# A change to a kernel

A Trainium2 kernel in raw Bass for eight cores. Each change is traced through the code before it is run; then its result is given, and at the end why.

## The inputs

The reference program's inputs, by name, type and shape, before any split over the cores:

~~~text
x: float32 [16, 64, 256]
ctx_1024: float32 [16, 64, 128]
fside_BxSx2_0: float32 [16, 64, 2]
mask_BxS2_bf1: bool [16, 64]
L0_attn_wq: float32 [256, 256]
L0_attn_bq: float32 [256]
L0_attn_wk: float32 [256, 256]
L0_attn_bk: float32 [256]
L0_attn_wv: float32 [256, 256]
L0_attn_bv: float32 [256]
L0_attn_wo: float32 [256, 256]
L0_attn_bo: float32 [256]
L0_xattn_Wq: float32 [256, 256]
L0_xattn_Wkv: float32 [128, 512]
L0_xattn_Wout: float32 [256, 256]
L0_xattn_bout: float32 [256]
L0_ffn_w_router: float32 [256, 128]
L0_ffn_w_gate: float32 [256, 1024]
L0_ffn_w_up: float32 [256, 1024]
L0_ffn_w_down: float32 [128, 256]
L0_ffn_amplitudes: float32 [128, 8, 2]
L0_ffn_expert_scale: float32 [128]
L0_ffn_shared_w_gate: float32 [256, 256]
L0_ffn_shared_w_up: float32 [256, 256]
L0_ffn_shared_w_down: float32 [256, 256]
L1_attn_w_qkv: float32 [256, 6144]
L1_attn_w_o: float32 [2048, 256]
L1_xattn_Wq: float32 [256, 2048]
L1_xattn_Wk: float32 [128, 1024]
L1_xattn_Wv: float32 [128, 1024]
L1_xattn_Wo: float32 [2048, 256]
L1_ffn_gate_w: float32 [16, 256]
L1_ffn_W1: float32 [16, 176, 256]
L1_ffn_W2: float32 [16, 256, 176]
L1_ffn_W3: float32 [16, 176, 256]
L1_ffn_Ws1: float32 [352, 256]
L1_ffn_Ws2: float32 [256, 352]
L1_ffn_Ws3: float32 [352, 256]
~~~

## The kernel

This version passes the check below. Parts that the changes do not touch are left out, as marked.

~~~python
from contextlib import ExitStack
import concourse.bass as bass
from concourse import mybir
F32 = mybir.dt.float32
F32R = mybir.dt.float32r
BF16 = mybir.dt.bfloat16
I32 = mybir.dt.int32
U32 = mybir.dt.uint32
U8 = mybir.dt.uint8
U16 = mybir.dt.uint16
ALU = mybir.AluOpType
ACT = mybir.ActivationFunctionType
AX_X = mybir.AxisListType.X
P = 128
B, S, D = 16, 64, 256
CORES = 8
NB = B // CORES
T = NB * S
KC = D // P
EPS_LN, EPS_MIX = 1e-5, 1e-8
HEADS_D, KV_E = 16, 8
K_MIX, E_MIX, TOPK, E_MOE = 8, 128, 4, 16
HID_F, SHARED_F = 176, 352
GROUP = 4
GROUPS_D = GROUPS_E = HEADS_D // GROUP
UNITS_F = SHARED_F + E_MOE * HID_F
CHUNKS_F = -(-UNITS_F // P)
WIDE_F = 2 * HID_F
BLOCKS_F = UNITS_F // WIDE_F
ENDS_F = [(b + 1) * WIDE_F // P if b < BLOCKS_F - 1 else CHUNKS_F for b in range(BLOCKS_F)]
CHUNKS_OF = [end - start for start, end in zip([0] + ENDS_F, ENDS_F)]
HIDDEN_F = 2 * KC * WIDE_F
PI = 3.141592653589793
TWO_PI_A = 6.28125
TWO_PI_B = 2 * PI - TWO_PI_A
PI_BELOW = 3.1415925
ROUND = 12582912.0
NO_LOGIT, PICKED = -3e38, 3e38
NO_SCORE = -1.0
CONST = {}
# ... lines 41 to 45 left out
CONST_WORDS = _at
PIECES = {}
def _place(region, at, names_words):
    for name, words in names_words:
        PIECES[name] = (region, at, words)
        at += words
    return at
# ... lines 53 to 59 left out
REGIONS = {"low": max(_low_end, _e_end), "mid": max(_mid_end, _f_mid), "own": _f_end}
SECOND = {f"d{g}": f"f{g + 1}" for g in range(GROUPS_D)} | dict(zip(("a_q", "a_k", "a_vo", "b_kv"), (f"f{b}" for b in range(5, BLOCKS_F))))
class Narrow:
    def __init__(self, name, width):
        self.name, self.width = name, width
        self.variants = 32 // width
        self.heads = D // width
        self.pairs = self.heads // 2
        self.steps = KC * self.variants // 2
    def chunk(self, n):
        return n * KC // self.steps
    def parts(self, n):
        return [(b, gp) for b in range(NB) if self.steps == KC or b == n % NB for gp in range(2)]
    def blocks(self, n):
        per = self.variants // 2
        return [(b, (self.chunk(n) * 2 + gp) * per * 2 + vp * 2) for b, gp in self.parts(n) for vp in range(per)]
HA, HB = Narrow("a", 16), Narrow("b", 8)
SCORE_BANK = {"a": (5, 2), "b": (4, 5, 0, 1)}
AV_BANKS = {"a": (3, 7), "b": (2, 7)}
ATTN_T_BANKS = {"a": (4, 6), "b": (3, 6)}
WIDE_C = ("c_shared", "c_g0", "c_u0", "c_g1", "c_u1")
SPLITS = ([(name, GROUP, D, 0) for name in WIDE_C] + [(f"d{g}", GROUP, 1024, 768) for g in range(GROUPS_D)]
          + [(f"e{g}", GROUP, 512, 256) for g in range(GROUPS_E)] + [(f"f{b}", CHUNKS_OF[b] - 1, D, 0) for b in range(BLOCKS_F)])
SPLIT_D = len(WIDE_C)
SPLIT_E = SPLIT_D + GROUPS_D
SPLIT_F = SPLIT_E + GROUPS_E
SPLIT_BUFS = 3
BUFS_F = 3
REST_PARTS = ((0, 2 * WIDE_F), (2 * WIDE_F, 3 * WIDE_F), (3 * WIDE_F, 4 * WIDE_F))
REST_ON_POOL = [(True, True, True)] * BUFS_F + [(False, False, False)] * (BLOCKS_F - BUFS_F)
BUSY_START, BUSY = 9, 6
SCORES_E, PROBS_T_E, VALUES_E = (4, 0), (5, 2), (6, 3)
def decoder(nc, A, out):
    ctx = ExitStack()
    with ctx:
        def sb(name, shape, dt=F32):
            return ctx.enter_context(nc.sbuf_tensor(name, shape, dt))
        def sem(name):
            return ctx.enter_context(nc.semaphore(name))
        ps = ctx.enter_context(nc.psum_tensor("ps", [P, 8, 512], F32))
        with nc.sbuf_tensor("f_hi", [P, BUFS_F, HIDDEN_F], F32R) as f_hi, nc.sbuf_tensor("f_lo", [P, BUFS_F, HIDDEN_F], F32R) as f_lo:
            pass
        region = {name: sb("w_" + name, [P, words]) for name, words in REGIONS.items()}
        x, normed, nT = sb("x_sb", [P, D]), sb("normed", [P, D]), sb("nT", [P, KC, T])
        x_hi, x_lo, ident_r = sb("x_hi", [P, D], F32R), sb("x_lo", [P, D], F32R), sb("ident_r", [P, P], F32R)
        const = sb("const", [P, CONST_WORDS])
        bias_rows, k_bias = sb("bias_rows", [P, 2, D]), sb("k_bias", [P, KC, 2])
        mask_u8 = sb("mask_u8", [P, T], U8)
        seq_ones, seq_ones_r = sb("seq_ones", [P, NB, P]), sb("seq_ones_r", [P, NB, P], F32R)
        w_hi, w_lo = (sb(name, [P, SPLIT_BUFS, GROUP, D], F32R) for name in ("w_hi", "w_lo"))
        g1_hi, g1_lo = (sb(name, [P, GROUP, D], F32R) for name in ("g1_hi", "g1_lo"))
        stats, mean_var = sb("stats", [P, 6]), sb("mean_var", [P, 2])
        var, rstd, minus_half = sb("var", [P, 1]), sb("rstd", [P, 1]), sb("minus_half", [P, 1])
        mix, mix_sum, amp_sq = sb("mix", [P, K_MIX]), sb("mix_sum", [P, 2]), sb("amp_sq", [P, K_MIX, 2])
        mask_bias, any_key = sb("mask_bias", [P, T]), sb("any_key", [P, 1])
        warm, busy = sb("warm", [P, 1]), sb("busy", [P, 512], BF16)
        areas = ExitStack()
        def ar(name, shape, dt=F32):
            return areas.enter_context(nc.sbuf_tensor(name, shape, dt))
        attn, attnT = ar("attn", [P, D]), ar("attnT", [P, KC, T])
        angle, turn, sines = ar("angle", [P, 2, 8]), ar("turn", [P, 2, 8]), ar("sines", [P, 2, P])
        tables = ar("tables", [P, 2, T])
        q_diag = ar("q_diag", [P, KC, NB, 4, S])
        nT_twice, ctx_twice = ar("nT_twice", [P, KC, NB, 2 * S]), ar("ctx_twice", [P, NB, 2 * S])
        k_var = {"a": ar("k_var_a", [P, KC, 2, T]), "b": ar("k_var_b", [P, KC, 4, T])}
        v_diag = {h.name: ar("v_diag_" + h.name, [P, NB, h.pairs, 2, h.width + 1]) for h in (HA, HB)}
        rot, rot_sw, k_rot = ar("rot", [P, KC, T]), ar("rot_sw", [P, KC, T]), ar("k_rot", [P, KC, T])
        kx, kx_sw = ar("kx", [P, KC, T]), ar("kx_sw", [P, KC, T])
        smax, srec = ar("smax", [P, 4, 8]), ar("srec", [P, KC, 16])
        e, eT = ar("e", [P, 4, 512]), ar("eT", [P, 4, 512])
        areas.close()
        logits, top8, left = ar("logits", [P, E_MIX + 4]), ar("top8", [P, 8]), ar("left", [P, E_MIX + 4])
        r_exp, r_pick, pickT = ar("r_exp", [P, E_MIX]), ar("r_pick", [P, E_MIX]), ar("pickT", [P, T])
        z_all, z_top, z_rec, coef = ar("z_all", [P, 1]), ar("z_top", [P, 1]), ar("z_rec", [P, 1]), ar("coef", [P, K_MIX])
        c_silu, c_t1 = ar("c_silu", [P, 2, 512]), ar("c_t1", [P, 2, 512])
        sh_silu, sh, shT = ar("sh_silu", [P, 256]), ar("sh", [P, 256]), ar("shT", [P, 2, T])
        basis, basisT = ar("basis", [P, P]), ar("basisT", [P, T])
        nT_hi, nT_lo = ar("nT_hi", [P, KC, T], F32R), ar("nT_lo", [P, KC, T], F32R)
        c_w_hi, c_w_lo = (ar(name, [P, GROUP, D], F32R) for name in ("c_w_hi", "c_w_lo"))
        areas.close()
        dq, dk = ar("dq", [P, GROUP, NB, S]), ar("dk", [P, GROUP, NB, S])
        d_p, d_max, d_sum = ar("d_p", [P, 2, GROUP, S]), ar("d_max", [P, 2, GROUP]), ar("d_sum", [P, 2, GROUP])
        d_v_sb, d_val = ar("d_v_sb", [P, GROUP, NB, S]), ar("d_val", [P, GROUP, NB, S])
        d_p_hi, d_p_lo = ar("d_p_hi", [P, GROUP, S], F32R), ar("d_p_lo", [P, GROUP, S], F32R)
        d_v_hi, d_v_lo = ar("d_v_hi", [P, 2, GROUP, T], F32R), ar("d_v_lo", [P, 2, GROUP, T], F32R)
        e_k, e_v = ar("e_k", [P, KV_E, T]), ar("e_v", [P, KV_E, P])
        eq, e_p = ar("eq", [P, 2, 2, NB, 2 * S]), ar("e_p", [P, GROUPS_E, 2, NB, S])
        e_max, e_sum = ar("e_max", [P, 2, 2, NB]), ar("e_sum", [P, 2, 2, NB])
        e_pT = ar("e_pT", [P, 2, 2, 2 * S])
        ea_hi, ea_lo = ar("ea_hi", [P, 2, GROUP, NB, S], F32R), ar("ea_lo", [P, 2, GROUP, NB, S], F32R)
        areas.close()
        f_silu, f_g = ar("f_silu", [P, 2, WIDE_F]), ar("f_g", [P, CHUNKS_F * P])
        f_n_hi, f_n_lo = ar("f_n_hi", [P, KC, T], F32R), ar("f_n_lo", [P, KC, T], F32R)
        f_g_hi, f_g_lo = ar("f_g_hi", [P, 2, 2 * T], F32R), ar("f_g_lo", [P, 2, 2 * T], F32R)
        f_gT = ar("f_gT", [P, 2, T])
        g_score, g_mask, g_pick = ar("g_score", [P, E_MOE]), ar("g_mask", [P, E_MOE + 4]), ar("g_pick", [P, E_MOE])
        g_top, g_rank, g_cmp, g_eq = ar("g_top", [P, 4]), ar("g_rank", [P, 4]), ar("g_cmp", [P, 4, 4]), ar("g_eq", [P, 4, 4])
        g_top8, g_left = ar("g_top8", [P, 8]), ar("g_left", [P, E_MOE + 4])
        g_sum, g_rec = ar("g_sum", [P, 1]), ar("g_rec", [P, 1])
        comb = ar("comb", [P, E_MOE])
        areas.close()
        x_in, const_in, bias_in, late_in, any_done = sem("x_in"), sem("const_in"), sem("bias_in"), sem("late_in"), sem("any_done")
        w_in = {name: sem("in_" + name + ("_" + SECOND[name] if name in SECOND else "")) for name in PIECES if name not in SECOND.values()}
        stored = sem("stored")
        nT_hi_done, nT_lo_done = sem("nT_hi_done"), sem("nT_lo_done")
        w_hi_done, w_lo_done, attnT0_done, attnT1_done = (
            sem(n) for n in ("w_hi_done", "w_lo_done", "attnT0_done", "attnT1_done"))
        ve_chain = sem("ve_chain")
        var_done, rstd_done = sem("var_done"), sem("rstd_done")
        busy_set, zeroed, pool_x, k_bias_done = sem("busy_set"), sem("zeroed"), sem("pool_x"), sem("k_bias_done")
        normed_done, ln_tr, nT0_done, nT1_done, y_full, x_kept = (
            sem(n) for n in ("normed_done", "ln_tr", "nT0_done", "nT1_done", "y_full", "x_kept"))
        angles, sined, trig_tr, trig_out = sem("angles"), sem("sined"), sem("trig_tr"), sem("trig_out")
        a_q, a_k, a_v = sem("a_q"), sem("a_k"), sem("a_v")
        nT_twiced, ctx_twiced = sem("nT_twiced"), sem("ctx_twiced")
        bk_mm, bv_mm, bk_scaled, bk_sum, b_q, b_scaled = (
            sem(n) for n in ("bk_mm", "bv_mm", "bk_scaled", "bk_sum", "b_q", "b_scaled"))
        hs = {h.name: {k: sem(f"{h.name}_{k}") for k in
                       ("qdiag_ve", "qdiag_other", "kvar", "vdiag_ve", "vdiag_act", "score", "sub", "exp", "tr",
                        "eT", "av", "attn", "attn_tr")} for h in (HA, HB)}
        (c_logit, c_router_out, c_sub, c_exp, c_pick, c_pickT, c_coef, c_gate, c_up, c_sh, c_silued,
         c_shsilu, c_shm, c_shT, c_shT_out, c_basis, c_basisT, c_basisT_out, mix_done) = (
            sem("c_" + n) for n in ("logit", "router_out", "sub", "exp", "pick", "pickT", "coef", "gate", "up",
                                    "sh", "silued", "shsilu", "shm", "shT", "shT_out", "basis", "basisT",
                                    "basisT_out", "mix_done"))
        (d_q, d_k, d_q_out, d_k_out, d_score, d_sub, d_exp, d_pd, d_csum, d_scaled, d_v, d_v_out, d_vd, d_o) = (
            sem("d_" + n) for n in ("q", "k", "q_out", "k_out", "score", "sub", "exp", "pd", "csum", "scaled", "v", "v_out", "vd", "o"))
        (e_kv, e_kv_out, e_q, e_q_out, e_score, e_sub, e_exp, e_pd, e_tr, e_pT_out, e_av, e_hi, e_lo, e_o) = (
            sem("e_" + n) for n in ("kv", "kv_out", "q", "q_out", "score", "sub", "exp", "pd", "tr", "pT_out", "av",
                                    "hi", "lo", "o"))
        (f_gate, f_sig, f_hid_hi, f_rest_pool, f_rest_ve, f_n_lo_done, f_n_kept, f_h1, f_h3, f_silued, f_gated, f_padded, f_tr,
         f_ghi, f_glo, f_down) = (
            sem("f_" + n) for n in ("gate", "sig", "hid_hi", "rest_pool", "rest_ve", "n_lo_done", "n_kept", "h1", "h3", "silued",
                                    "gated", "padded", "tr", "ghi", "glo", "down"))
        def cst(name):
            lo, hi = CONST[name]
            return const[:, lo:hi]
        def w(name, lo, hi):
            reg, at, _ = PIECES[name]
            return region[reg][:, at + lo:at + hi]
        def landing(name):
            return (w_in[name], 16) if name in w_in else (w_in[next(first for first in SECOND if SECOND[first] == name)], 32)
        def split_src(n):
            name, chunks, step, first = SPLITS[n]
            at = HIDDEN_F + D if n >= SPLIT_F else 0
            return w(name, at, at + chunks * step).rearrange("p (c s) -> p c s", s=step)[:, :, first:first + D]
        def split_buffer(n, lasting, of_c):
            if SPLIT_BUFS <= n < SPLIT_D:
                return of_c[n - SPLIT_BUFS][:]
            return lasting[:, (n if n < SPLIT_BUFS else n - SPLIT_D) % SPLIT_BUFS, 0:SPLITS[n][1], :]
        def split_hi(n):
            return split_buffer(n, w_hi, (g1_hi, c_w_hi))
        def split_lo(n):
            return split_buffer(n, w_lo, (g1_lo, c_w_lo))
        ident = cst("ident")
        ctxT = w("ctx", 0, T)
        y = ps[:, 1, 0:D]
        def bcast(ap, shape):
            return ap.unsqueeze(len(ap.shape)).to_broadcast(shape)
        def bias_col(n, c):
            return cst("bias_col")[:, n * KC + c:n * KC + c + 1]
        def quad(g):
            return slice(32 * g, 32 * g + 32)
        def seq(b):
            return slice(S * b, S * b + S)
        def rests_done(n, c):
            return sum(chunks for _, chunks, _, _ in SPLITS[:n]) + c + 1
        def products_done(n):
            if n < SPLIT_BUFS:
                return ((c_sh, 1), (c_gate, 1), (c_up, 2))[n]
            for first, groups, done, blk in ((SPLIT_D, GROUPS_D, d_o, 3), (SPLIT_E, GROUPS_E, e_o, 4), (SPLIT_F, BLOCKS_F, f_down, 5)):
                if n < first + groups:
                    return (y_full, blk + 1) if n == first + groups - 1 else (done, n - first + 1)
        def hidden_rest_done(b, part):
            on_pool = REST_ON_POOL[b][part]
            units = [on == on_pool for parts in REST_ON_POOL[:b] for on in parts] + [on == on_pool for on in REST_ON_POOL[b][:part + 1]]
            return (f_rest_pool if on_pool else f_rest_ve), sum(units)
        def hidden_rest(engine, b, part):
            lo, hi = REST_PARTS[part]
            if b < BUFS_F and part == 0:
                engine.wait_ge(e_q, b + 2)
            engine.wait_ge(f_hid_hi, 2 * b + (1 if part == 0 else 2))
            done, n = hidden_rest_done(b, part)
            engine.tensor_tensor(f_lo[:, b % BUFS_F, lo:hi], w(f"f{b}", lo, hi), f_hi[:, b % BUFS_F, lo:hi], ALU.subtract).then_inc(done, 1)
            engine.wait_ge(done, n)
        block = ctx.enter_context(nc.Block())
        @block.sync
        def _(sp):
            def load(name):
                _, _, words = PIECES[name]
                sp.dma_start(w(name, 0, words), A["w_" + name]).then_inc(landing(name)[0], 16)
            sp.dma_start(x[:], A["x"]).then_inc(x_in, 16)
            sp.dma_start(const[:], A["const"]).then_inc(const_in, 16)
            for name in ("a_q", "a_k", "a_vo", "ctx", "b_kv"):
                load(name)
            sp.dma_start(bias_rows[:], A["bias_rows"].to_broadcast([P, 2, D])).then_inc(bias_in, 16)
            for name in ("b_q", "b_o", "c_router", "c_shared", "c_g0", "c_u0", "c_g1", "c_u1", "c_down"):
                load(name)
            sp.dma_start(mask_u8[:], A["mask"]).then_inc(late_in, 16)
            for g in range(GROUPS_D):
                load(f"d{g}")
            for name in ("f_gate", "f0"):
                load(name)
            sp.wait_ge(y_full, 3)
            for name in ["e_k", "e_v"] + [f"e{g}" for g in range(GROUPS_E)]:
                load(name)
            sp.wait_ge(y_full, 4)
            for b in range(1, BLOCKS_F):
                load(f"f{b}")
            sp.wait_ge(x_kept, 9)
            sp.dma_start(out, x[:]).then_inc(stored, 16)
            sp.wait_ge(stored, 16)
        @block.tensor
        def _(pe):
            def mm(o, lhsT, rhs, start, stop):
                return pe.matmul(o, lhsT, rhs, start=start, stop=stop, skip_group_check=True)
            def model_width(o, operands, first_of=None):
                for k in range(KC):
                    if first_of is not None:
                        pe.wait_ge((nT0_done, nT1_done)[k], first_of + 1)
                    last = mm(o, *operands(k), k == 0, k == KC - 1)
                return last
            def residual(blk, first=True):
                if blk < 2:
                    pe.wait_ge(pool_x, blk + 1)
                    mm(y, ident, x[:], first, False)
                elif blk == 2:
                    pe.wait_ge(x_kept, 2)
                    mm(y, ident, x[:], first, False)
                else:
                    pe.wait_ge(x_kept, 2 * blk - 2)
                    mm(y, ident_r[:], x_hi[:], first, False)
                    mm(y, ident_r[:], x_lo[:], False, False)
            def output(n, c, hi, lo, last, first=False):
                w_h, w_l = split_hi(n)[:, c, :], split_lo(n)[:, c, :]
                mm(y, hi, w_h, first, False)
                mm(y, lo, w_h, False, False)
                pe.wait_ge(w_lo_done, rests_done(n, c))
                return mm(y, hi, w_l, False, last)
            def keep_busy(n):
                for _ in range(n):
                    mm(ps[:, 0, :], busy[:, 0:P], busy[:], True, True)
            def normed_transposes(blk):
                for k in range(KC):
                    pe.wait_ge(normed_done, KC * blk + k + 1)
                    pe.transpose(ps[:, 7 * k, 0:P], normed[:, k * P:(k + 1) * P], ident).then_inc(ln_tr, 1)
            def narrow_scores(h, n):
                z = hs[h.name]
                bank, width = SCORE_BANK[h.name][n], h.variants * S
                c = h.chunk(n)
                for i, (b, gp) in enumerate(h.parts(n)):
                    last = mm(ps[:, bank, i * width:(i + 1) * width],
                              q_diag[:, c, b, 2 * gp:2 * gp + 2, :].rearrange("p g q -> p (g q)"),
                              k_var[h.name][:, c, :, seq(b)], True, True)
                last.then_inc(z["score"], 1)
            def probs_transposes(h, n):
                z = hs[h.name]
                pe.wait_ge(z["exp"], n + 1)
                for i in range(4):
                    last = pe.transpose(ps[:, SCORE_BANK[h.name][n], i * P:(i + 1) * P], e[:, n, i * P:(i + 1) * P], ident)
                last.then_inc(z["tr"], 1)
            def narrow_values(h, n):
                z, width = hs[h.name], 2 * (h.width + 1)
                pe.wait_ge(z["eT"], n + 1)
                for i, (b, first) in enumerate(h.blocks(n)):
                    for g2 in range(2):
                        p = first + g2
                        at = p % (h.pairs // KC) * width
                        last = mm(ps[seq(b), AV_BANKS[h.name][h.chunk(n)], at:at + width],
                                  eT[:, n, i * P + g2 * S:i * P + (g2 + 1) * S],
                                  v_diag[h.name][:, b, p].rearrange("p v d -> p (v d)"), True, True)
                last.then_inc(z["av"], 1)
            def narrow_output(h, wo, lo, blk):
                z = hs[h.name]
                residual(blk)
                for c in range(KC):
                    pe.wait_ge(z["attn"], c + 1)
                    pe.transpose(ps[:, ATTN_T_BANKS[h.name][c], 0:P], attn[:, c * P:(c + 1) * P], ident).then_inc(z["attn_tr"], 1)
                pe.wait_ge(w_in[wo], 16)
                for c in range(KC):
                    pe.wait_ge((attnT0_done, attnT1_done)[c], blk + 1)
                    last = mm(y, attnT[:, c, :], w(wo, lo + c * D, lo + (c + 1) * D), False, c == KC - 1)
                last.then_inc(y_full, 1)
            pe.wait_ge(busy_set, 1)
            keep_busy(BUSY_START)
            pe.wait_ge(const_in, 16)
            normed_transposes(0)
            for piece, bank, apart, done in (("a_q", 2, 1, a_q), ("a_k", 4, 2, a_k)):
                pe.wait_ge(w_in[piece], 16)
                for c in range(KC):
                    model_width(ps[:, bank + apart * c, 0:P], lambda k: (
                        w(piece, k * D + c * P, k * D + (c + 1) * P), nT[:, k, :]),
                        0 if piece == "a_q" and c == 0 else None).then_inc(done, 1)
            pe.wait_ge(sined, 1)
            for i in range(2):
                last = pe.transpose(ps[:, 7, i * P:(i + 1) * P], sines[:, i, :], ident)
            last.then_inc(trig_tr, 1)
            za = hs["a"]
            for c in range(KC):
                pe.wait_ge(za["qdiag_ve"], 3 * c + 3)
                pe.wait_ge(za["qdiag_other"], c + 1)
                pe.wait_ge(za["kvar"], 2 * c + 2)
                narrow_scores(HA, c)
            pe.wait_ge(w_in["a_vo"], 16)
            pe.wait_ge(nT_twiced, 1)
            for b in range(NB):
                last = model_width(ps[:, 1, b * D:(b + 1) * D], lambda k: (nT_twice[:, k, b, :], w("a_vo", k * D, (k + 1) * D)))
            last.then_inc(a_v, 1)
            probs_transposes(HA, 0)
            pe.wait_ge(w_in["ctx"], 16)
            pe.wait_ge(w_in["b_kv"], 16)
            for i in range(2 * KC):
                last = mm(ps[:, 0, i * P:(i + 1) * P], w("b_kv", i * P, (i + 1) * P), ctxT, True, True)
            last.then_inc(bk_mm, 1)
            probs_transposes(HA, 1)
            pe.wait_ge(za["vdiag_ve"], 1)
            pe.wait_ge(za["vdiag_act"], 1)
            pe.wait_ge(trig_out, 1)
            for n in range(HA.steps):
                narrow_values(HA, n)
            narrow_output(HA, "a_vo", KC * D, 0)
            pe.wait_ge(ctx_twiced, 1)
            for b in range(NB):
                last = mm(ps[:, 5, b * D:(b + 1) * D], ctx_twice[:, b, :], w("b_kv", 2 * D, 3 * D), True, True)
            last.then_inc(bv_mm, 1)
            pe.wait_ge(bk_scaled, 2)
            keep_busy(BUSY // 2)
            normed_transposes(1)
            pe.wait_ge(w_in["b_q"], 16)
            for c in range(KC):
                for bank, at in ((2 + 4 * c, 0), (3 + 4 * c, KC * D)):
                    model_width(ps[:, bank, 0:P], lambda k: (
                        w("b_q", at + k * D + c * P, at + k * D + (c + 1) * P), nT[:, k, :]),
                        1 if c == at == 0 else None).then_inc(b_q, 1)
            zb = hs["b"]
            pe.wait_ge(zb["kvar"], 1)
            pe.wait_ge(zb["qdiag_ve"], 3)
            pe.wait_ge(zb["qdiag_other"], 1)
            narrow_scores(HB, 0)
            pe.wait_ge(zb["vdiag_ve"], 1)
            pe.wait_ge(zb["vdiag_act"], 1)
            narrow_scores(HB, 1)
            pe.wait_ge(zb["qdiag_ve"], 6)
            pe.wait_ge(zb["qdiag_other"], 2)
            narrow_scores(HB, 2)
            probs_transposes(HB, 0)
            pe.wait_ge(x_kept, 1)
            narrow_scores(HB, 3)
            probs_transposes(HB, 1)
            narrow_values(HB, 0)
            probs_transposes(HB, 2)
            narrow_values(HB, 1)
            probs_transposes(HB, 3)
            narrow_values(HB, 2)
            narrow_values(HB, 3)
            narrow_output(HB, "b_o", 0, 1)
            keep_busy(BUSY)
            normed_transposes(2)
            pe.wait_ge(w_in["c_router"], 16)
            model_width(ps[:, 2, 0:E_MIX], lambda k: (nT[:, k, :], w("c_router", k * E_MIX, (k + 1) * E_MIX)), 2).then_inc(c_logit, 1)
            def wide(bank, name, done, lo=0, hi=512, at=0):
                n = WIDE_C.index(name)
                o, w_h, w_l = ps[:, bank, at:at + hi - lo], *(t(n).rearrange("p c s -> p (c s)") for t in (split_hi, split_lo))
                pe.wait_ge(w_hi_done, n + 1)
                for k in range(KC):
                    mm(o, nT_hi[:, k, :], w_h[:, k * 512 + lo:k * 512 + hi], k == 0, False)
                pe.wait_ge(nT_lo_done, 1)
                for k in range(KC):
                    mm(o, nT_lo[:, k, :], w_h[:, k * 512 + lo:k * 512 + hi], False, False)
                for k in range(KC):
                    pe.wait_ge(w_lo_done, rests_done(n, (k * 512 + hi) // D - 1))
                    last = mm(o, nT_hi[:, k, :], w_l[:, k * 512 + lo:k * 512 + hi], False, k == KC - 1)
                if done:
                    last.then_inc(done, 1)
            pe.wait_ge(nT_hi_done, 1)
            wide(3, "c_shared", c_sh)
            wide(4, "c_g0", c_gate)
            pe.wait_ge(c_pick, 1)
            pe.wait_ge(c_router_out, 1)
            pe.transpose(ps[:, 2, 0:T], r_pick[:], ident).then_inc(c_pickT, 1)
            wide(6, "c_u0", c_up, 0, 256)
            pe.wait_ge(c_router_out, 2)
            pe.wait_ge(mix_done, 1)
            mm(ps[:, 2, 0:K_MIX], pickT[:], mix[:], True, True).then_inc(c_coef, 1)
            wide(0, "c_u0", c_up, 256, 512)
            wide(5, "c_g1", c_gate)
            wide(7, "c_u1", c_up, 0, 256)
            pe.wait_ge(c_silued, 1)
            wide(4, "c_u1", c_up, 256, 512)
            pe.wait_ge(w_in["c_down"], 16)
            pe.wait_ge(c_shm, 1)
            for j in range(2):
                last = pe.transpose(ps[:, 3, j * P:(j + 1) * P], sh[:, j * P:(j + 1) * P], ident)
            last.then_inc(c_shT, 1)
            residual(2)
            pe.wait_ge(c_shT_out, 1)
            for j in range(2):
                mm(y, shT[:, j, :], w("c_down", j * D, (j + 1) * D), False, False)
            pe.wait_ge(c_basis, 1)
            pe.transpose(ps[:, 2, 0:T], basis[:], ident).then_inc(c_basisT, 1)
            pe.wait_ge(c_basisT_out, 1)
            mm(y, basisT[:], w("c_down", 2 * D, 3 * D), False, True).then_inc(y_full, 1)
            keep_busy(BUSY)
            normed_transposes(3)
            def project_d(g, bank, part, done):
                for h in range(GROUP):
                    last = model_width(ps[:, bank, h * T:(h + 1) * T], lambda k: (
                        w(f"d{g}", h * 1024 + (part * KC + k) * P, h * 1024 + (part * KC + k + 1) * P), nT[:, k, :]),
                        3 if g == part == h == 0 else None)
                last.then_inc(done, 1)
            def column_sums_d(g):
                pe.wait_ge(d_pd, g + 1)
                if g:
                    pe.wait_ge(d_scaled, g)
                for b in range(NB):
                    cols = ps[:, 5, b * GROUP * S:(b + 1) * GROUP * S]
                    mm(cols, seq_ones_r[:, b, :], d_p_hi[:].rearrange("p h k -> p (h k)"), True, False)
                    last = mm(cols, seq_ones_r[:, b, :], d_p_lo[:].rearrange("p h k -> p (h k)"), False, True)
                last.then_inc(d_csum, 1)
            def output_d(g, heads=range(GROUP)):
                pe.wait_ge(w_hi_done, SPLIT_D + g + 1)
                for h in heads:
                    if h % 2 == 0:
                        pe.wait_ge(d_vd, 2 * g + h // 2 + 1)
                    final = g == GROUPS_D - 1 and h == GROUP - 1
                    last = output(SPLIT_D + g, h, d_v_hi[:, g % 2, h], d_v_lo[:, g % 2, h], final, g == 0 and h == 0)
                if heads[-1] == GROUP - 1:
                    last.then_inc(y_full if final else d_o, 1)
            def keys_for_e(i):
                pe.wait_ge(w_in["e_k"], 16)
                pe.wait_ge(d_q_out, GROUPS_D)
                pe.wait_ge(d_k_out, GROUPS_D)
                for j in range(GROUP):
                    kv = i * GROUP + j
                    last = mm(ps[:, 2 + i, j * T:(j + 1) * T], w("e_k", kv * P, (kv + 1) * P), ctxT, True, True)
                last.then_inc(e_kv, 1)
            def values_for_e():
                pe.wait_ge(w_in["e_v"], 16)
                pe.wait_ge(d_sub, GROUPS_D)
                pe.wait_ge(d_v_out, GROUPS_D - 1)
                for i in range(2):
                    mm(ps[:, 4 + 2 * i, :], ctxT, w("e_v", i * 512, (i + 1) * 512), True, True).then_inc(e_kv, 1)
            def scores_d(g):
                pe.wait_ge(d_q_out, g + 1)
                pe.wait_ge(d_k_out, g + 1)
                if g:
                    pe.wait_ge(d_sub, g)
                for h in range(GROUP):
                    for b in range(NB):
                        last = mm(ps[seq(b), 4, h * S:(h + 1) * S], dq[:, h, b, :], dk[:, h, b, :], True, True)
                last.then_inc(d_score, 1)
            def values_d(g):
                if g >= 2:
                    pe.wait_ge(d_v_out, g - 1)
                project_d(g, 6 + g % 2, 2, d_v)
            for g in range(GROUPS_D):
                pe.wait_ge(w_in[f"d{g}"], 16)
                if g:
                    pe.wait_ge(d_q_out, g)
                project_d(g, 2, 0, d_q)
                if g:
                    pe.wait_ge(d_k_out, g)
                project_d(g, 3, 1, d_k)
                if g:
                    column_sums_d(g - 1)
                if g < GROUPS_D - 1:
                    values_d(g)
                    scores_d(g)
                    if 0 < g < GROUPS_D - 2:
                        output_d(g - 1)
                else:
                    output_d(g - 2, range(GROUP // 2))
                    scores_d(g)
                    values_d(g)
            output_d(GROUPS_D - 3, range(GROUP // 2, GROUP))
            keys_for_e(0)
            residual(3, False)
            column_sums_d(GROUPS_D - 1)
            keys_for_e(1)
            output_d(GROUPS_D - 2)
            output_d(GROUPS_D - 1)
            values_for_e()
            normed_transposes(4)
            def queries_e(g):
                pe.wait_ge(w_in[f"e{g}"], 16)
                pe.wait_ge(e_kv_out, g + 1 if g < 2 else 4)
                if g >= 2:
                    pe.wait_ge(e_q_out, g - 1)
                for h in range(GROUP):
                    last = model_width(ps[:, 2 + g % 2, h * T:(h + 1) * T], lambda k: (
                        w(f"e{g}", h * 512 + k * P, h * 512 + (k + 1) * P), nT[:, k, :]),
                        4 if g == h == 0 else None)
                last.then_inc(e_q, 1)
            def scores_e(g):
                pe.wait_ge(e_q_out, g + 1)
                pe.wait_ge(e_kv_out, 4)
                if g >= 2:
                    pe.wait_ge(e_sub, 2 * g - 3)
                for j in range(2):
                    for b in range(NB):
                        last = mm(ps[:, SCORES_E[g % 2], (j * NB + b) * T:(j * NB + b + 1) * T], eq[:, g % 2, j, b, :],
                                  e_k[:, g * 2 + j, :], True, True)
                last.then_inc(e_score, 1)
            def probs_e(g):
                pe.wait_ge(e_pd, g + 1)
                if g == 1:
                    pe.wait_ge(e_q_out, 3)
                if g >= 2:
                    pe.wait_ge(e_pT_out, g - 1)
                for j in range(2):
                    last = pe.transpose(ps[:, PROBS_T_E[g % 2], j * P:(j + 1) * P], e_p[:, g, j].rearrange("p b k -> p (b k)"), ident)
                last.then_inc(e_tr, 1)
            def values_e(g):
                pe.wait_ge(e_pT_out, g + 1)
                if g == 1:
                    pe.wait_ge(e_q_out, 4)
                    pe.wait_ge(e_sub, 5)
                if g >= 2:
                    pe.wait_ge(e_hi, g - 1)
                    pe.wait_ge(e_lo, 2 * g - 2)
                for b in range(NB):
                    for j in range(2):
                        last = mm(ps[:, VALUES_E[g % 2] + b, 2 * j * S:(2 * j + 2) * S], e_v[seq(b), g * 2 + j, :],
                                  e_pT[seq(b), g % 2, j, :], True, True)
                last.then_inc(e_av, 1)
            def output_e(g, heads=range(GROUP)):
                pe.wait_ge(w_hi_done, SPLIT_E + g + 1)
                pe.wait_ge(e_hi, g + 1)
                for h in heads:
                    if h % 2 == 0:
                        pe.wait_ge(e_lo, 2 * g + h // 2 + 1)
                    final = g == GROUPS_E - 1 and h == GROUP - 1
                    hi, lo = (t[:, g % 2, h].rearrange("p b q -> p (b q)") for t in (ea_hi, ea_lo))
                    last = output(SPLIT_E + g, h, hi, lo, final)
                if heads[-1] == GROUP - 1:
                    last.then_inc(y_full if final else e_o, 1)
            queries_e(0)
            queries_e(1)
            scores_e(0)
            scores_e(1)
            queries_e(2)
            queries_e(3)
            probs_e(0)
            scores_e(2)
            values_e(0)
            probs_e(1)
            scores_e(3)
            residual(4)
            values_e(1)
            output_e(0, range(GROUP // 2))
            probs_e(2)
            output_e(0, range(GROUP // 2, GROUP))
            values_e(2)
            output_e(1, range(GROUP // 2))
            probs_e(3)
            output_e(1, range(GROUP // 2, GROUP))
            values_e(3)
            output_e(2)
            output_e(3)
            keep_busy(BUSY)
            normed_transposes(5)
            def hidden_f(b, part, bank, done):
                buf, at = b % BUFS_F, part * KC * WIDE_F
                h = ps[:, bank + b % 2, 0:WIDE_F]
                if b >= 2:
                    pe.wait_ge(f_silued if part == 0 else f_gated, b - 1)
# ... lines 626 to 640 left out
            def gate_f():
                pe.wait_ge(w_in["f_gate"], 16)
                pe.wait_ge(f_n_kept, 2)
                model_width(ps[:, 0, 2 * P:2 * P + E_MOE], lambda k: (nT[:, k, :], w("f_gate", k * E_MOE, (k + 1) * E_MOE))).then_inc(f_gate, 1)
            def transposes_f(b):
                pe.wait_ge(f_gated, b + 1)
                if b == BLOCKS_F - 1:
                    pe.wait_ge(f_padded, 1)
                if b >= 2:
                    pe.wait_ge(f_ghi, b - 1)
                    pe.wait_ge(f_glo, b - 1)
                for i in range(CHUNKS_OF[b]):
                    c = ENDS_F[b] - CHUNKS_OF[b] + i
                    last = pe.transpose(ps[:, 6 + b % 2, i * T:(i + 1) * T], f_g[:, c * P:(c + 1) * P], ident)
                last.then_inc(f_tr, 1)
# ... lines 656 to 688 left out
        def _(act):
            def copy(dst, src):
                return act.activation(dst, src, ACT.Copy)
            def keep_input(blk):
                act.wait_ge(normed_done, KC * (blk + 1))
                copy(x[:] if blk < 3 else x_hi[:], y).then_inc(x_kept, 1)
            def normed_T(blk):
                act.wait_ge(ln_tr, KC * (blk + 1))
                copy(nT[:, 1, :], ps[:, 7, 0:P]).then_inc(nT1_done, 1)
                if blk:
                    keep_input(blk)
            def round_weights(n):
                act.wait_ge(*landing(SPLITS[n][0]))
                if n >= SPLIT_D:
                    act.wait_ge(*products_done(n - (SPLIT_D if n < SPLIT_D + SPLIT_BUFS else SPLIT_BUFS)))
                copy(split_hi(n), split_src(n)).then_inc(w_hi_done, 1)
            def narrow_exp(h, n):
                z = hs[h.name]
                act.wait_ge(z["sub"], n + 1)
                act.activation(e[:, n, :], e[:, n, :], ACT.Exp, scale=float(h.width) ** -0.5).then_inc(z["exp"], 1)
            def narrow_eT(h, n):
                z = hs[h.name]
                act.wait_ge(z["tr"], n + 1)
                copy(eT[:, n, :], ps[:, SCORE_BANK[h.name][n], :]).then_inc(z["eT"], 1)
            def narrow_values(h, bank):
                src = ps[0:S, bank, :].rearrange("p (b n v d) -> p b n v d", b=NB, v=2, d=h.width)
                copy(v_diag[h.name][0:S, :, :, 0, 0:h.width], src[:, :, :, 0, :]).then_inc(hs[h.name]["vdiag_act"], 1)
            def narrow_attnT(h):
                z = hs[h.name]
                act.wait_ge(z["attn_tr"], 1)
                src = ps[:, ATTN_T_BANKS[h.name][0], 0:P]
                if h is HA:
                    act.activation(attnT[:, 0, :], src, ACT.Identity, bias=bias_col(2, 0)).then_inc(attnT0_done, 1)
                else:
                    copy(attnT[:, 0, :], src).then_inc(attnT0_done, 1)
# ... lines 724 to 787 left out
            def exp_d(g):
                act.wait_ge(d_sub, g + 1)
                act.activation(d_p[:, g % 2], d_p[:, g % 2], ACT.Exp, scale=float(P) ** -0.5).then_inc(d_exp, 1)
            def values_d(g):
                act.wait_ge(d_v, g + 1)
                if g:
                    act.wait_ge(d_scaled, g)
                copy(d_v_sb[:].rearrange("p h b k -> p (h b k)"), ps[:, 6 + g % 2, :]).then_inc(d_v_out, 1)
# ... lines 796 to 820 left out
            def queries_e(g):
                act.wait_ge(e_q, g + 1)
                if g >= 2:
                    act.wait_ge(e_score, g - 1)
                for j in range(2):
                    last = copy(eq[:, g % 2, j].rearrange("p b (h q) -> p b h q", h=2),
                                ps[:, 2 + g % 2, j * 2 * T:(j + 1) * 2 * T].rearrange("p (h b q) -> p b h q", h=2, b=NB))
                last.then_inc(e_q_out, 1)
            def exp_e(g):
                act.wait_ge(e_sub, 2 * g + 2)
                act.activation(e_p[:, g], e_p[:, g], ACT.Exp, scale=float(P) ** -0.5).then_inc(e_exp, 1)
            def probs_e(g):
                act.wait_ge(e_tr, g + 1)
                if g >= 2:
                    act.wait_ge(e_av, g - 1)
                copy(e_pT[:, g % 2].rearrange("p j q -> p (j q)"), ps[:, PROBS_T_E[g % 2], 0:GROUP * S]).then_inc(e_pT_out, 1)
            def values_e(g):
                act.wait_ge(e_av, g + 1)
                if g >= 2:
                    act.wait_ge(e_o, g - 1)
                copy(ea_hi[:, g % 2].rearrange("p h b q -> p b h q"),
                     ps[:, VALUES_E[g % 2]:VALUES_E[g % 2] + NB, 0:GROUP * S].rearrange("p b (h q) -> p b h q", h=GROUP)).then_inc(e_hi, 1)
            def round_hidden(b, part):
                if b < BUFS_F:
                    act.wait_ge(e_kv_out, 4)
                    act.wait_ge(e_q, b + 1)
                    act.wait_ge(w_lo_done, rests_done(SPLIT_E + b, GROUP - 1))
                else:
                    act.wait_ge((f_h1, f_h3)[part], b - BUFS_F + 1)
                act.wait_ge(*landing(f"f{b}"))
                lo, hi = part * KC * WIDE_F, (part + 1) * KC * WIDE_F
                copy(f_hi[:, b % BUFS_F, lo:hi], w(f"f{b}", lo, hi)).then_inc(f_hid_hi, 1)
# ... lines 853 to 887 left out
            def gated_hi(b):
                n = CHUNKS_OF[b] * T
                act.wait_ge(f_tr, b + 1)
                if b >= 2:
                    act.wait_ge(f_down, b - 1)
                copy(f_gT[:, b % 2, :], ps[:, 6 + b % 2, 0:T])
                copy(f_g_hi[:, b % 2, 0:n - T], ps[:, 6 + b % 2, T:n]).then_inc(f_ghi, 1)
# ... lines 895 to 915 left out
            def fill(first, end):
                for n in range(first, end):
                    pool.memset(*fills[n]).then_inc(zeroed, 1)
                    pool.wait_ge(zeroed, n + 1)
            def rstd_of(blk):
                pool.wait_ge(var_done, blk + 1)
                pool.tensor_tensor(rstd[:], var[:], minus_half[:], ALU.pow).then_inc(rstd_done, 1)
            def add_bias(row):
                pool.wait_ge(bias_in, 16)
                if row:
                    pool.wait_ge(x_kept, row)
                else:
                    pool.wait_ge(normed_done, KC)
                pool.tensor_tensor(x[:], x[:], bias_rows[:, row, :], ALU.add).then_inc(pool_x, 1)
                pool.wait_ge(pool_x, row + 1)
            def rest_of_weights(n, chunks=None):
                pool.wait_ge(w_hi_done, n + 1)
                for c in chunks or range(SPLITS[n][1]):
                    pool.tensor_tensor(split_lo(n)[:, c], split_src(n)[:, c], split_hi(n)[:, c], ALU.subtract).then_inc(w_lo_done, 1)
                    pool.wait_ge(w_lo_done, rests_done(n, c))
# ... lines 936 to 960 left out
            def hidden_rests(b):
                for part in range(3):
                    if REST_ON_POOL[b][part]:
                        hidden_rest(pool, b, part)
# ... lines 965 to 990 left out
        def _(ve):
            chained = 0
            def small(instruction):
                nonlocal chained
                instruction.then_inc(ve_chain, 1)
                chained += 1
                ve.wait_ge(ve_chain, chained)
            def split(hi, lo, src):
                small(ve.tensor_copy(hi, src))
                return ve.tensor_tensor(lo, src, hi, ALU.subtract)
            def layernorm(blk):
                src = y if blk else x[:]
                if blk:
                    ve.wait_ge(y_full, blk)
                small(ve.bn_stats(stats[:], src))
                small(ve.bn_aggr(mean_var[:], stats[:]))
                ve.tensor_scalar(var[:], mean_var[:, 1:2], EPS_LN, None, ALU.add).then_inc(var_done, 1)
                small(ve.tensor_scalar(normed[:], src, mean_var[:, 0:1], None, ALU.subtract))
                ve.wait_ge(rstd_done, blk + 1)
                for k in range(KC):
                    chunk = normed[:, k * P:(k + 1) * P]
                    ve.tensor_scalar(chunk, chunk, rstd[:], None, ALU.mult).then_inc(normed_done, 1)
            def later(instruction):
                nonlocal chained
                instruction.then_inc(ve_chain, 1)
                chained += 1
            def normed_T(blk):
                ve.wait_ge(ln_tr, KC * blk + 1)
                ve.tensor_copy(nT[:, 0, :], ps[:, 0, 0:P]).then_inc(nT0_done, 1)
            def rest_of_input(blk):
                ve.wait_ge(x_kept, 2 * blk - 3)
                ve.tensor_tensor(x_lo[:], y, x_hi[:], ALU.subtract).then_inc(x_kept, 1)
            def narrow_softmax(h, n):
                z, s3 = hs[h.name], ps[:, SCORE_BANK[h.name][n], :].rearrange("p (s k) -> p s k", k=S)
                ve.wait_ge(z["score"], n + 1)
                small(ve.tensor_reduce(smax[:, n, :], s3, AX_X, ALU.max))
                ve.tensor_tensor(e[:, n, :].rearrange("p (s k) -> p s k", k=S), s3, bcast(smax[:, n, :], [P, 8, S]),
                                 ALU.subtract).then_inc(z["sub"], 1)
            def narrow_values(h, bank):
                src = ps[S:P, bank, :].rearrange("p (b n v d) -> p b n v d", b=NB, v=2, d=h.width)
                ve.tensor_copy(v_diag[h.name][S:P, :, :, 1, 0:h.width], src[:, :, :, 1, :]).then_inc(hs[h.name]["vdiag_ve"], 1)
            def narrow_normalise(h):
# ... lines 1033 to 1039 left out
                ve.wait_ge(z["attn_tr"], KC)
                src = ps[:, ATTN_T_BANKS[h.name][1], 0:P]
                if h is HA:
                    ve.tensor_scalar(attnT[:, 1, :], src, bias_col(2, 1), None, ALU.add).then_inc(attnT1_done, 1)
                else:
                    ve.tensor_copy(attnT[:, 1, :], src).then_inc(attnT1_done, 1)
            ve.memset(busy[:], 0.0).then_inc(busy_set, 1)
            def bias_of_keys():
                ve.wait_ge(const_in, 16)
                for c in range(KC):
                    last = ve.tensor_scalar(k_bias[:, c, :], cst("mask_a"), bias_col(1, c), None, ALU.mult)
                last.then_inc(k_bias_done, 1)
# ... lines 1052 to 1099 left out
            def rotate_queries(c):
                for n, (dst, bank, table) in enumerate(((rot, 2 + 4 * c, 1), (rot_sw, 3 + 4 * c, 0))):
                    ve.wait_ge(b_q, 2 * c + n + 1)
                    ve.tensor_tensor(dst[:, c, :], ps[:, bank, 0:P], tables[:, table, :], ALU.mult).then_inc(b_scaled, 1)
                ve.wait_ge(b_scaled, 2 * c + 2)
                for g in range(3):
                    rows = quad(g)
                    ve.tensor_tensor(q_diag[rows, c, :, g, :], rot[rows, c].rearrange("p (b q) -> p b q", b=NB),
                                     rot_sw[rows, c].rearrange("p (b q) -> p b q", b=NB), ALU.add).then_inc(hs["b"]["qdiag_ve"], 1)
# ... lines 1109 to 1135 left out
            ve.tensor_tensor(sh[:], sh_silu[:], ps[:, 3, 256:512], ALU.mult).then_inc(c_shm, 1)
            def units(n, half, bank, lo, hi):
                ve.wait_ge(c_silued, half + 1)
                ve.wait_ge(c_up, n + 1)
                return ve.tensor_tensor(c_t1[:, half, lo:hi], c_silu[:, half, lo:hi], ps[:, bank, 0:hi - lo], ALU.mult)
            def add_expert(k):
                t1 = c_t1[:, k // 4, (k % 4) * P:(k % 4 + 1) * P]
                return ve.scalar_tensor_tensor(out=basis[:], in0=t1, scalar=coef[:, k:k + 1], in1=basis[:], op0=ALU.mult, op1=ALU.add)
# ... lines 1144 to 1161 left out
            def value_parts_d(g):
                return [t.rearrange("p h t -> p (h t)") for t in (d_val[:].rearrange("p h b k -> p h (b k)"), d_v_hi[:, g % 2], d_v_lo[:, g % 2])]
            def round_values_d(g):
                if g >= 2:
                    ve.wait_ge(d_o, g - 1)
                src, hi, _ = value_parts_d(g)
                return ve.tensor_copy(hi, src)
            def rest_of_values_d(g):
                src, hi, lo = value_parts_d(g)
                for n in range(2):
                    half = slice(n * GROUP // 2 * T, (n + 1) * GROUP // 2 * T)
                    ve.tensor_tensor(lo[:, half], src[:, half], hi[:, half], ALU.subtract).then_inc(d_vd, 1)
# ... lines 1174 to 1217 left out
            def exponents_e(g):
                own = ps[:, SCORES_E[g % 2], :].rearrange("p (j m k) -> p j m k", j=2, k=S)[:, :, 0:4:3, :]
                addend = mask_bias[:].rearrange("p (b k) -> p b k", b=NB).unsqueeze(1).to_broadcast([P, 2, NB, S])
                p3, mx = e_p[:, g].rearrange("p j b k -> p (j b) k"), e_max[:, g % 2].rearrange("p j b -> p (j b)")
                ve.wait_ge(e_score, g + 1)
                ve.tensor_tensor(e_p[:, g], own, addend, ALU.add).then_inc(e_sub, 1)
                ve.wait_ge(e_sub, 2 * g + 1)
                small(ve.tensor_reduce(mx, p3, AX_X, ALU.max))
                ve.tensor_tensor(p3, p3, bcast(mx, [P, GROUP, S]), ALU.subtract).then_inc(e_sub, 1)
            def probs_e(g):
                p3, total = e_p[:, g].rearrange("p j b k -> p (j b) k"), e_sum[:, g % 2].rearrange("p j b -> p (j b)")
                ve.wait_ge(e_exp, g + 1)
                small(ve.tensor_reduce(total, p3, AX_X, ALU.add))
                small(ve.reciprocal(total, total))
                ve.tensor_tensor(p3, p3, bcast(total, [P, GROUP, S]), ALU.mult).then_inc(e_pd, 1)
            def values_e(g):
                ve.wait_ge(e_av, g + 1)
                if g >= 2:
                    ve.wait_ge(e_o, g - 1)
                ve.wait_ge(e_hi, g + 1)
                for half in range(2):
                    heads = slice(half * GROUP // 2, (half + 1) * GROUP // 2)
                    own = ps[:, VALUES_E[g % 2]:VALUES_E[g % 2] + NB, half * GROUP // 2 * S:(half + 1) * GROUP // 2 * S].rearrange("p b (h q) -> p b h q", q=S)
                    hi, lo = (t[:, g % 2, heads].rearrange("p h b q -> p b h q") for t in (ea_hi, ea_lo))
                    ve.tensor_tensor(lo, own, hi, ALU.subtract).then_inc(e_lo, 1)
# ... lines 1243 to 1284 left out
            def gated(b):
                bank = ps[:, 4 + b % 2, 0:WIDE_F]
                ve.wait_ge(f_silued, b + 1)
                ve.wait_ge(f_h3, b + 1)
                if b == 0:
                    ve.tensor_tensor(f_g[:, 0:SHARED_F], f_silu[:, 0, :], bank, ALU.mult).then_inc(f_gated, 1)
                    return
                for j in range(2):
                    units, expert = slice(j * HID_F, (j + 1) * HID_F), 2 * (b - 1) + j
                    at = b * WIDE_F + j * HID_F
                    last = ve.scalar_tensor_tensor(out=f_g[:, at:at + HID_F], in0=f_silu[:, b % 2, units], scalar=comb[:, expert:expert + 1],
                                                   in1=bank[:, units], op0=ALU.mult, op1=ALU.mult)
                last.then_inc(f_gated, 1)
            def gated_lo(b):
                n = CHUNKS_OF[b] * T
                ve.wait_ge(f_ghi, b + 1)
                ve.tensor_tensor(f_g_lo[:, b % 2, 0:n - T], ps[:, 6 + b % 2, T:n], f_g_hi[:, b % 2, 0:n - T], ALU.subtract).then_inc(f_glo, 1)
# ... lines 1302 to 1318 left out
def _chunks(w):
    k = w.shape[0] // P
    return w.reshape(k, P, w.shape[1]).transpose(1, 0, 2).reshape(P, -1)
def _slot_columns(h):
    import numpy as np
    f = np.arange(D).reshape(KC, 2, 2, h.variants // 2, 2, h.width)
    return f.transpose(0, 1, 3, 2, 4, 5).reshape(-1)
def _shared_layouts(i):
    import numpy as np
    def cat(*a):
        return np.ascontiguousarray(np.concatenate(a, axis=1))
# ... lines 1330 to 1364 left out
def _const(i, own):
# ... lines 1366 to 1371 left out
    parts = {
        "ident": np.eye(P, dtype=np.float32), "iota": np.tile(p.astype(np.float32), (P, 1)),
        "bias_col": np.concatenate([b.reshape(KC, P).T for b in (i["L0_attn_bq"], i["L0_attn_bk"], i["L0_attn_bv"][_slot_columns(HA)])], axis=1),
        "lower": np.tile(lower.reshape(1, -1), (P, 1)),
# ... lines 1376 to 1378 left out
        "pos": i["fside_BxSx2_0"][own].reshape(T, 2), "freqs": np.tile(freqs.reshape(1, -1), (T, 1)),
    }
    return np.concatenate([parts[n] for n in CONST], axis=1)
def _core_layouts(i, core):
    import numpy as np
    own = slice(core * NB, (core + 1) * NB)
    return {
        "x": i["x"][own].reshape(T, D), "w_ctx": i["ctx_1024"][own].reshape(T, P).T,
        "const": _const(i, own),
        "mask": np.tile(i["mask_BxS2_bf1"][own].view(np.uint8).reshape(1, T), (P, 1)),
    }
_INS = ['x', 'ctx_1024', 'fside_BxSx2_0', 'mask_BxS2_bf1', 'L0_attn_wq', 'L0_attn_bq', 'L0_attn_wk', 'L0_attn_bk',
# ... lines 1391 to 1395 left out
def kernel(**inputs):
# ... lines 1397 to 1405 left out
    aps = {n[3:]: nc.dram_tensor(n, a.shape, _mybir.dt.from_np(a.dtype), kind="ExternalInput").ap()
           for n, a in maps[0].items()}
    out = nc.dram_tensor("out", (T, D), _mybir.dt.float32, kind="ExternalOutput").ap()
# ... lines 1409 to 1412 left out
~~~

## The check

Each version is built for the chip and then run in the instruction-level simulator with its race detector on. The run must end, and the outputs must be finite and agree with the reference within bounds. A version can fail by a data race, a semaphore race, a deadlock, NaN or inf, wrong values, a read of memory that it has not written, or a refusal by the build. The simulator fills memory that was never written with NaN and refuses most reads of bytes that still belong to an earlier tile.

## Change 1, to the kernel above

~~~diff
--- before.py
+++ after.py
@@ -296,9 +296,9 @@
                 mm(y, lo, w_h, False, False)
                 pe.wait_ge(w_lo_done, rests_done(n, c))
                 return mm(y, hi, w_l, False, last)
-            def keep_busy(n):
+            def keep_busy(n, bank=0):
                 for _ in range(n):
-                    mm(ps[:, 0, :], busy[:, 0:P], busy[:], True, True)
+                    mm(ps[:, bank, :], busy[:, 0:P], busy[:], True, True)
             def normed_transposes(blk):
                 for k in range(KC):
                     pe.wait_ge(normed_done, KC * blk + k + 1)
@@ -402,16 +402,19 @@
             pe.wait_ge(zb["qdiag_ve"], 6)
             pe.wait_ge(zb["qdiag_other"], 2)
             narrow_scores(HB, 2)
+            keep_busy(2, ATTN_T_BANKS["b"][0])
             probs_transposes(HB, 0)
             pe.wait_ge(x_kept, 1)
             narrow_scores(HB, 3)
             probs_transposes(HB, 1)
             narrow_values(HB, 0)
+            keep_busy(1, ATTN_T_BANKS["b"][0])
             probs_transposes(HB, 2)
             narrow_values(HB, 1)
             probs_transposes(HB, 3)
             narrow_values(HB, 2)
             narrow_values(HB, 3)
+            keep_busy(2, ATTN_T_BANKS["b"][0])
             narrow_output(HB, "b_o", 0, 1)
             keep_busy(BUSY)
             normed_transposes(2)
~~~

### Trace

1. The diff, hunk by hunk.
 - `keep_busy` gains `bank=0` and writes `ps[:, bank, :]`: PSUM only, operands still `busy`.
 - `keep_busy(2, ATTN_T_BANKS["b"][0])` after `narrow_scores(HB, 2)`. The index is `(3, 6)[0]`, so bank 3.
 - `keep_busy(1, ...)` after `narrow_values(HB, 0)`: bank 3.
 - `keep_busy(2, ...)` before `narrow_output(HB, "b_o", 0, 1)`: bank 3.
 No semaphore, wait or SBUF write is added.

2. The helper. Existing calls `keep_busy(BUSY_START)`, `keep_busy(BUSY // 2)` and `keep_busy(BUSY)` pass one argument, so they still write bank 0. Each matmul has `busy[:, 0:P]` (128 x 128 BF16) stationary and `busy[:]` (128 x 512) moving. The output is 512 fp32, which is 2048 bytes, exactly one bank; the Trainium skill's page on PSUM allows one matmul at most one bank. The operands were set by `ve.memset(busy[:], 0.0).then_inc(busy_set, 1)`, and the PE passed `pe.wait_ge(busy_set, 1)` at its start. `busy` is allocated through `sb`, outside the reused `areas`.

3. Who holds bank 3 when the first new call runs? In the query loop of B, c=0 gives banks 2 and 3, and c=1 gives banks 6 and 7. So bank 3 holds the swapped queries of chunk 0 in columns 0 to 127. Their reader is `rotate_queries(0)`: `dst[:, c, :], ps[:, bank, 0:P], tables...` with bank `3 + 4 * c` = 3, incrementing `b_scaled`.

4. Can the first new matmul overwrite bank 3 while VectorE still reads it? `rotate_queries(0)` reads bank 2 (`b_scaled` to 1) and bank 3 (to 2), then executes `ve.wait_ge(b_scaled, 2 * c + 2)`, which is 2. Only after that does it issue three additions that raise `hs["b"]["qdiag_ve"]` to 3. Chunk 1 reads banks 6 and 7, waits for 4, and raises it to 6. The PE passed `pe.wait_ge(zb["qdiag_ve"], 3)` before `narrow_scores(HB, 0)` and `pe.wait_ge(zb["qdiag_ve"], 6)` before `narrow_scores(HB, 2)`. The new call comes after both waits, so completed reads of bank 3 precede its write.

5. Is anything live in bank 3 that a later step still wants? After the multiplication the data is in `rot_sw`, in SBUF. `qdiag_other` must be the fourth quad, whose code is among the left-out lines; the PE has in any case waited for 2 before the new call. Scores of B sit in `SCORE_BANK["b"]` = 4, 5, 0, 1, and values in `AV_BANKS["b"]` = 2, 7. None is bank 3. Block A used bank 3 for queries and for `AV_BANKS["a"][0]`; the B queries had already overwritten that bank.

6. Does another engine access bank 3 during the first two calls? VectorE's `narrow_softmax` reads banks 4, 5, 0, 1; ScalarE's `narrow_eT` copies the same four. Normalisation of B is partly left out; its operands should be the value banks, while the printed tail reads `ATTN_T_BANKS[h.name][1]` = 6. ScalarE's `narrow_attnT` reads bank 3, but behind `act.wait_ge(z["attn_tr"], 1)`, an increment made after all three new calls. No colliding access appears in the printed lines.

7. Could `start=True` clear accumulation state in use elsewhere? By the Trainium skill's PSUM page, the clear covers the 2 KiB bank written and its quadrants only. Bank 1, which holds `y`, is untouched, and `residual(1)` opens its group after the third call. Bank 3 has no open group: the B queries closed theirs with `k == KC - 1`.

8. The third call against its neighbour. Next in bank 3 is `pe.transpose(ps[:, 3, 0:P], attn[:, 0:128], ident)`, on the same PE. The skill's TensorE page says MATMULs start and complete in program order, so the two zero products land first. All use the full 128-row array, hence no different row tiles meet in one bank. The transpose replaces columns 0 to 127, exactly those that `narrow_attnT` reads after `attn_tr` reaches 1. Columns 128 to 511 hold zeros and are not read there.

9. Later uses: the next printed write of bank 3 is `wide(3, "c_shared", c_sh)`, starting with `k == 0`, so leftovers are overwritten. Its order after ScalarE's read follows from `attnT0_done` at 2, awaited in `narrow_output`.

10. Deadlock: the five matmuls neither wait nor increment. The `last.then_inc` calls stay inside their own helpers, so counts for `score`, `tr`, `av` and `attn_tr` do not shift.

11. Weighing. The riskiest new access is the first bank 3 write against `rotate_queries(0)`'s read; `ve.wait_ge(b_scaled, 2 * c + 2)` followed by the PE's waits on `qdiag_ve` closes it. What remains is an unseen reader of bank 3 in left-out lines, to which nothing printed points. The forecast is a pass.

Verdict before the run: it passes the check (chance of passing: 95 in 100).

### Result

The version passed the check. It also gave the right result on a Trainium2 chip.

## Why change 1 passed

A near version failed with a data race:

~~~text
PsumBankConflict: PSUM bank conflict (core 0): DVE READ(ps) and the earlier PE WRITE(ps) both use PSUM bank 0, partitions 0-31, and nothing orders them: the earlier instruction is PE instruction #89 and engine DVE is only synchronized with PE instructions through #87.
Prior Instruction I-231 :  PE Matmult out=[dt.float32@ps_set:[[4096, 128], [1, 512]]] in=[dt.bfloat16@busy_set:[[512, 128], [1, 512]], dt.bfloat16@busy_set:[[512, 128], [1, 128]]] start_tensor_calc=True stop_tensor_calc=True tile_size=(128, 128) tile_position=(0, 0) 
[cut]
~~~

From that version to this one:

~~~diff
--- before.py
+++ after.py
@@ -297,7 +297,7 @@
                 pe.wait_ge(w_lo_done, rests_done(n, c))
                 return mm(y, hi, w_l, False, last)
-            def keep_busy(n):
+            def keep_busy(n, bank=0):
                 for _ in range(n):
-                    mm(ps[:, 0, :], busy[:, 0:P], busy[:], True, True)
+                    mm(ps[:, bank, :], busy[:, 0:P], busy[:], True, True)
             def normed_transposes(blk):
                 for k in range(KC):
@@ -403,5 +403,5 @@
             pe.wait_ge(zb["qdiag_other"], 2)
             narrow_scores(HB, 2)
-            keep_busy(2)
+            keep_busy(2, ATTN_T_BANKS["b"][0])
             probs_transposes(HB, 0)
             pe.wait_ge(x_kept, 1)
@@ -409,5 +409,5 @@
             probs_transposes(HB, 1)
             narrow_values(HB, 0)
-            keep_busy(1)
+            keep_busy(1, ATTN_T_BANKS["b"][0])
             probs_transposes(HB, 2)
             narrow_values(HB, 1)
@@ -415,5 +415,5 @@
             narrow_values(HB, 2)
             narrow_values(HB, 3)
-            keep_busy(2)
+            keep_busy(2, ATTN_T_BANKS["b"][0])
             narrow_output(HB, "b_o", 0, 1)
             keep_busy(BUSY)
~~~

The easiest place to break it was the bank chosen for the idle products. Between `narrow_scores(HB, 2)` and the later transposes, `SCORE_BANK["b"]` = (4, 5, 0, 1) makes bank 0 the live scores of step 2. `narrow_softmax` reads them after `ve.wait_ge(z["score"], n + 1)`, and the product that raises that semaphore precedes `keep_busy(2)`.

The near version's message shows the result: a DVE read of bank 0 against PE matmul #89 on `busy_set`, with DVE synchronized only through #87. Counting one for each matmul and transpose in the printed PE code, `narrow_scores(HB, 2)` ends at #87, which carries the increment, and the two products of the first new call are #88 and #89. So the pair is the second of these products and the softmax read. The zeros would also replace scores.

Here `ATTN_T_BANKS["b"][0]` is bank 3. Its earlier reader, `rotate_queries(0)`, finishes before `qdiag_ve` reaches 3, because of `ve.wait_ge(b_scaled, 2 * c + 2)`. The PE waits for 3 and then 6 before the first new call. The next use is the PE's own transpose, and the skill's TensorE page has matmuls complete in program order.

The rule, from the skill's PSUM page and the message, is that two engines may not access one bank and quadrant together.

The trace in hindsight. The forecast was right, and step 4 decided it: the `b_scaled` wait and the PE's `qdiag_ve` waits order bank 3. Step 5 is false in "had already overwritten that bank": the B queries write `0:P`, columns 0 to 127 of 512, while A's values reach 4 x 34 = 136 columns. The PE's wait on A's `attn`, before its transposes, likely covers their reader.

Step 7's "Bank 1, which holds `y`" fails at the second and third calls: `narrow_scores(HB, 3)` has put scores there by then. The finding stands.

Step 6 guessed at `narrow_normalise`, and step 5 at the maker of `qdiag_other`, the first partly left out and the second not printed at all. The pass settles the doubt over an unseen reader of bank 3 for the checker, and the correct chip result agrees.

To carry over. When filler matmuls are added between existing PE steps, find who last read the chosen PSUM bank, and check that a PE wait already passed covers that read and that no live scores sit there for another engine.
